# A change to a kernel

A Trainium2 kernel in raw Bass. Each change is traced through the code before it is run; then its result is given, and at the end why.

## The inputs

From the reference program:

~~~python
kernel_name = 'mk_adaln_d1_jaxref_r4_884b7f'
~~~

The reference program's inputs, by name, type and shape:

~~~text
L0_attn_x: float32 [2, 1024, 512]
L0_attn_Wq: float32 [512, 2048]
L0_attn_Wk: float32 [512, 512]
L0_attn_Wv: float32 [512, 512]
L0_attn_Wo: float32 [2048, 512]
L0_ffn_w_gate_up: float32 [4096, 512]
L0_ffn_w_proj: float32 [512, 2048]
L0_c: float32 [2, 512]
L0_wmod: float32 [512, 3072]
~~~

## The kernel

This version passes the check below. Parts that the changes do not touch are left out, as marked.

~~~python
from contextlib import ExitStack
import concourse.bass as bass
import numpy as np
from concourse import mybir
ALU = mybir.AluOpType
ACT = mybir.ActivationFunctionType
AX = mybir.AxisListType
F32 = mybir.dt.float32
F32R = mybir.dt.float32r
BF16 = mybir.dt.bfloat16
P = 128
B, S, E = 2, 1024, 512
T = B * S
H, KVH, D = 32, 8, 64
GQ = H // KVH
HID = 4 * E
QG = 64
CT = E // P
NCH = T // 512
ST = S // P
# ... lines 21 to 34 left out
    def __init__(self, eng, sem, base=0):
        self.eng, self.sem, self.base, self.n = eng, sem, base, 0
# ... lines 37 to 51 left out
def prologue(nc, x, c, wmod, ident_in, gates_dram, ident, modT, hT_hi, hT_lo, prefetch):
    with ExitStack() as ctx:
        sb = lambda n, s, d: ctx.enter_context(nc.sbuf_tensor(n, s, d))
        sem = lambda n: ctx.enter_context(nc.semaphore(n))
# ... lines 56 to 69 left out
        ps = ctx.enter_context(nc.psum_tensor("ps_a", [P, 8, 512], F32))
# ... lines 71 to 75 left out
        gate_in = sem("a_gate_in")
        silu_done, c_turned, cs_ready = sem("a_silu"), sem("a_cT"), sem("a_cs")
        mod_done, gates_mm, modT_done, gates_done, gates_out = (
            sem("a_mod"), sem("a_gmm"), sem("a_modT"), sem("a_gates"), sem("a_gout"))
        graw_copied = sem("a_graw")
        link_dve, var_ready, sqrt_done = sem("a_link"), sem("a_var"), sem("a_sqrt")
        xn_ready, tr_done, h_ready, split_done = sem("a_xn"), sem("a_tr"), sem("a_h"), sem("a_split")
        block = ctx.enter_context(nc.Block())
        def modulate(act, n):
            b = n * B // NCH
            cols = slice(512 * n, 512 * n + 512)
            if n == 0:
                act.wait_ge(modT_done, 2)
            for k in range(CT):
# ... lines 90 to 95 left out
                act.activation(hT_hi[:, k, cols], h, ACT.Identity, bias=bias, scale=scale).then_inc(h_ready, 1)
        @block.sync
        def _(sp):
            sp.dma_start(c_rows[:], c.rearrange("b (k p) -> (b k) p", p=P)).then_inc(c_in, 16)
            sp.dma_start(ident[:], ident_in).then_inc(id_in, 16)
# ... lines 101 to 117 left out
            for v in range(2):
                for n in range(NCH):
                    sp.dma_start(gates_dram[v, n:n + 1, :], graw[n * B // NCH:n * B // NCH + 1, v, :]).then_inc(gates_out, 16)
            sp.wait_ge(gates_out, 16 * 2 * NCH)
# ... lines 122 to 132 left out
        def _(dve):
# ... lines 134 to 153 left out
            def split(n):
                cols = slice(512 * n, 512 * n + 512)
# ... lines 156 to 165 left out
            dve.tensor_copy(cs[:], ps[:, C_BANK, 0:B * CT]).then_inc(cs_ready, 1)
# ... lines 167 to 181 left out
            dve.tensor_copy(graw[:], ps[0:B, 6:8, :]).then_inc(graw_copied, 1)
# ... lines 183 to 186 left out
            dve.scalar_tensor_tensor(out=graw[:], in0=graw[:], scalar=0.25, in1=gsgn[:], op0=ALU.max,
                                     op1=ALU.mult).then_inc(gates_done, 1)
        @block.tensor
        def _(pe):
# ... lines 191 to 215 left out
            pe.transpose(ps[:, C_BANK, 0:B * CT], cs_rows[:], ident[0:B * CT, 0:B * CT]).then_inc(c_turned, 1)
# ... lines 217 to 228 left out
BIG = [7, 6, 5, 4]
TILES = [(p, i, j) for p in range(4) for i in (BIG[p], 7 - BIG[p]) for j in range(i + 1)]
NT = len(TILES)
PAIRS = 8
LAG = 2
P_RING = 3
S_BANK, T_BANK, O_BANK, X_BANK = 0, 4, 6, 7
ROWS = [(0, 0), (0, 1), (0, 2), (0, 3), (1, 0), (1, 1), (1, 2), (1, 3)]
# ... lines 237 to 247 left out
DEN_COLS = 32
# ... lines 249 to 253 left out
class Events:
    def __init__(self, sem, amounts, here):
        self.sem, self.per = sem, sum(amounts)
        self.upto = [sum(amounts[:n + 1]) for n in range(len(amounts))]
        self.early = self.per - sum(amounts[:here]) if here is not None else 0
    def await_(self, eng, g, n):
        n, more = n % len(self.upto), n // len(self.upto)
        value = g * self.per + (self.upto[n] + self.early + more * self.per)
        if not (isinstance(value, int) and value <= 0):
            eng.wait_ge(self.sem, value)
WN = GQ * D + 2 * D
def load_weights(sp, wq, wk, wv, w_raw, w_in, g):
    for w, at, n in ((wq, 0, GQ * D), (wk, GQ * D, D), (wv, GQ * D + D, D)):
        src = w.rearrange("(k p) (g n) -> g p k n", p=P, g=KVH)
        sp.dma_start(w_raw[:, :, at:at + n], src[bass.ds(g, 1)].rearrange("g p k n -> (g p) k n")).then_inc(w_in, 16)
def attention(nc, wq, wk, wv, w_gu, w_p, consts_in, w_in, w_raw, cos, sin, mask, ident, hT_hi, hT_lo, ot_dram, rden_dram,
              tern_gu, tern_p):
    with ExitStack() as ctx:
        sb = lambda n, s, d: ctx.enter_context(nc.sbuf_tensor(n, s, d))
        sem = lambda n: ctx.enter_context(nc.semaphore("b_" + n))
# ... lines 274 to 280 left out
        q_hl = sb("q_hl", [P, GQ, S], F32R)
        k_hh = sb("k_hh", [P, B, S], F32R)
        k_l0 = sb("k_l0", [P, B, S], F32R)
        v_hl = sb("v_hl", [P, B, ST, P], F32R)
        p_32 = sb("p_32", [P, 2, GQ, 9 * P], F32)
        p_hi = sb("p_hi", [P, P_RING, 512], F32R)
# ... lines 287 to 293 stand in the diff
        rd_turned = sb("rd_turned", [P, 2, DEN_COLS], F32)
        wf = sb("wf", [P, UW], F32)
        w_abs = sb("w_abs", [P, UW], BF16)
# ... lines 297 to 300 left out
        above = sb("above", [P, NG], F32)
        ps = ctx.enter_context(nc.psum_tensor("ps_b", [P, 8, 512], F32))
        consts_ready, pads_ready, k_scaled, whi_ready, w_ready = [sem(n) for n in (
# ... lines 304 to 317 stand in the diff
        rows_s = Events(s_ready, [1] * RB, RB - ROWS_BEFORE)
# ... lines 319 to 326 stand in the diff
        V = [n for n, x in enumerate(X_USES) if x[0] == "v"]
        V_HERE = len([n for n in V if n < X_HERE])
        kv_vt, kv_lo = [Events(s, [1] * len(KV), KV_HERE) for s in (vt_ready, k_ready)]
        kv_hi = Events(khi_ready, [2] * len(KV), KV_HERE)
        v_high = Events(vhi_ready, [1] * len(V), V_HERE)
# ... lines 332 to 335 left out
        buf_swap = [Events(swapped[i], [32 if X_USES[n][0] == "kv" else 64 for n in BUF[i]], BUF_HERE[i]) for i in range(2)]
        buf_sum = [Events(rotated[i], [1] * len(BUF[i]), BUF_HERE[i]) for i in range(2)]
        q_high = [Events(qhi_ready[i], [1] * len(QBUF[i]), QBUF_HERE[i]) for i in range(2)]
        q_low = [Events(qlo_ready[i], [1] * len(QBUF[i]), QBUF_HERE[i]) for i in range(2)]
        q_place = [Events(q_placed[i], [64] * len(QBUF[i]), QBUF_HERE[i]) for i in range(2)]
        pairs_rd, pairs_flip = [Events(s, [1] * PAIRS, None) for s in (rd_ready, rd_flipped)]
        pairs_out = Events(rd_out, [64] * PAIRS, None)
        units_in, units_out = [Events(s, [16] * UNITS, None) for s in (wf_in, tern_out)]
        units_abs, units_sign, units_sum, units_scale, units_above, units_picked, units_hat, units_dif, units_mag, units_tern = [
            Events(s, [1] * UNITS, None) for s in (abs_ready, sign_ready, gsum_ready, gscale_ready, above_ready, picked, hat_ready,
                                                   dif_ready, mag_ready, tern_ready)]
        splits_in = Events(w_in, [48], 0)
        splits_scaled, splits_hi, splits_lo = [Events(s, [1], 0) for s in (k_scaled, whi_ready, w_ready)]
        half = [slice(0, D), slice(D, P)]
        class Body:
# ... lines 351 to 354 left out
            def rows(self, T, delay):
                out = []
                for r in range(RB):
                    at = r // 8 * 9 + ROW_AT[r % 8] + delay
                    ranges = (-1, KVH - 2) if r // 8 == PAIRS - 1 else (0, KVH - 1)
# ... lines 360 to 377 left out
            def pairs(self, T, delay):
                return [(self.g - back if back else self.g, n) for n in range(PAIRS) for back in range(2)
                        if 9 * n + delay - STEPS * back == T and self.holds(back, 0, KVH - 1)]
# ... lines 381 to 383 left out
            def blocks(self, T, delay):
                out = []
                for n in range(2 * PAIRS):
                    end = 9 * (n // 2) + (8 if n % 2 else BIG[n // 2 % 4])
                    for back in range(2):
                        if end + delay - STEPS * back == T and self.holds(back, 0, KVH - 1):
                            out.append((self.g - back if back else self.g, n))
                return out
# ... lines 392 to 405 left out
        def tile_of(T):
            p, i, j = TILES[T % NT]
            big = i == BIG[p]
            return T // NT, p % 2, i, j, (j if big else BIG[p] + 1 + j), 2 * (T // 9) + (0 if big else 1)
        def row_of(r):
            pair, k = divmod(r, 8)
# ... lines 412 to 425 left out
        def unit_of(g, u, gu, down):
            if u < 4:
                return gu[bass.ds(g, 1), u].rearrange("g p d -> (g p) d")
            return down[bass.ds(g, 1), u - 4].rearrange("g p r h -> (g p) r h")
# ... lines 430 to 433 left out
            return q[:, 0:4:3, :] if kind == "qx" else q[:, 1:3, :]
        def kv_cols(part):
            return slice(part * 512, part * 512 + 512)
# ... lines 437 to 442 stand in the diff
                blocks_o.await_(sp, g, n)
                sp.dma_start(o_low[:, n % 2, :], o_sb[D:P, n % 2, :]).then_inc(o_shifted[n % 2], 16)
            def store(g, n):
                pair, small = divmod(n, 2)
# ... lines 447 to 453 stand in the diff
                uses_done.await_(sp, g, n)
                for i in range(2 if kind == "kv" else 4):
                    sp.dma_start(rot_x[32 * i:32 * i + 32, buf, :],
                                 rot_s[32 * (i ^ 1):32 * (i ^ 1) + 32, buf, :]).then_inc(swapped[buf], 16)
            def place(g, n):
                kind, unit, hp, _ = X_USES[n]
                buf = buf_of(n)
                q_low[buf].await_(sp, g, QBUF[buf].index(n))
                for h in range(2):
                    for at, src in ((half[0], rot_s), (half[1], rot_x)):
# ... lines 464 to 478 stand in the diff
                sp.dma_start(to, unit_tile(u, w_hat)).then_inc(tern_out, 16)
            def step(body, T):
                for g, n in body.blocks(T, LAG + 1):
                    shift(g, n)
                for g, n, _ in body.uses(T, 5, kinds=("kv", "qx", "qy")):
# ... lines 484 to 498 stand in the diff
                    sp.wait_ge(w_ready, body.g + 1)
                    load_weights(sp, wq, wk, wv, w_raw, w_in, body.g + 1)
# ... lines 501 to 506 stand in the diff
            pe.wait_ge(consts_ready, 2)
            pe.wait_ge(pads_ready, 2)
            def await_x(g, n):
# ... lines 510 to 512 left out
            def project(g, n, k):
# ... lines 514 to 518 left out
                at = GQ * D if kind == "kv" else part * P
                w = slice(at, at + P)
# ... lines 521 to 560 left out
            def turn(g, T):
                unit, parity, i, j, column, block_ = tile_of(T)
# ... lines 563 to 569 left out
            def values(g, T):
                unit, parity, i, j, column, block_ = tile_of(T)
# ... lines 572 to 574 left out
                if j == 0:
                    blocks_o.await_(pe, g, block_ - 1)
# ... lines 577 to 595 left out
        def _(act):
            gu_g = w_gu.rearrange("(g u p) d -> g u p d", g=KVH, p=P)
            wp_g = w_p.rearrange("(u r p) (g h) -> g u p r h", u=2, p=P, g=KVH)
            act.wait_ge(consts_in, 48)
            act.copy(ident_r[:], ident[:]).then_inc(consts_ready, 1)
# ... lines 601 to 605 left out
            def copy_out(g, n):
                pair, small = divmod(n, 2)
                tiles_pv.await_(act, g, 9 * pair + (8 if small else BIG[pair % 4]))
                blocks_out[n % 2].await_(act, g, n // 2 - 1)
                act.copy(o_sb[:, n % 2, :], ps[:, O_BANK, :]).then_inc(o_copied, 1)
            def exponentials(g, r):
                unit, parity, i, h, column, k = row_of(r)
                rows_m.await_(act, g, r)
# ... lines 614 to 620 stand in the diff
                    k_cols = w_raw[:, :, GQ * D:GQ * D + D]
                    act.activation(k_cols, k_cols, ACT.Copy, scale=D ** -0.5).then_inc(k_scaled, 1)
                    splits_scaled.await_(act, body.g, 0)
# ... lines 624 to 627 left out
                for g, n in body.blocks(T, LAG):
                    copy_out(g, n)
                for g, r in body.rows(T, 1):
                    exponentials(g, r)
                for g, n, _ in body.uses(T, 4, kinds=("kv",)):
# ... lines 633 to 635 left out
                    act.copy(rot_c[D:P, buf, :], ps[D:P, X_BANK, :]).then_inc(vt_ready, 1)
                for g, n, _ in body.uses(T, 1, kinds=("v",)):
# ... lines 638 to 640 left out
                    act.copy(v_hl[:, unit, :, 0:D],
                             ps[:, X_BANK, :].rearrange("p (t d) -> p t d", d=D)).then_inc(vhi_ready, 1)
                for g, n, _ in body.uses(T, 8, kinds=("kv",)):
# ... lines 644 to 646 left out
                    for rows in half:
                        act.copy(k_hh[rows, unit, kv_cols(part)], rot_c[0:D, part, :]).then_inc(khi_ready, 1)
# ... lines 649 to 662 left out
        def _(dve):
# ... lines 664 to 675 left out
            def rotary_products(g, n):
# ... lines 677 to 679 left out
                rows = D if kind == "kv" else P
                if kind == "kv":
                    out = [r[0:rows, buf, :] for r in (rot_c, rot_s)]
                    src = ps[0:rows, X_BANK, :]
                    by = [t[0:rows, kv_cols(part)] for t in (cos, sin)]
                else:
                    out = [r[:, buf, :].rearrange("p (q c) -> p q c", q=2) for r in (rot_c, rot_s)]
                    src = ps[:, X_BANK, :].rearrange("p (q c) -> p q c", q=2)
                    by = [quarters(t[:], kind) for t in (cos, sin)]
                dve.tensor_tensor(out[0], src, by[0], ALU.mult)
                dve.tensor_tensor(out[1], src, by[1], ALU.mult).then_inc(x_used, 1)
            def step(body, T):
# ... lines 692 to 694 left out
                for g, r in body.rows(T, 1):
                    maximum(g, r)
                for g, n, _ in body.uses(T, 1, kinds=("v",)):
                    unit = X_USES[n][1]
                    v_high.await_(dve, g, V.index(n))
                    dve.tensor_tensor(v_hl[:, unit, :, D:P], ps[:, X_BANK, :].rearrange("p (t d) -> p t d", d=D),
                                      v_hl[:, unit, :, 0:D].bitcast(F32), ALU.subtract).then_inc(x_used, 1)
                for g, t in body.tile(T, 0):
                    low(g, t)
                for g, n in body.pairs(T, 0):
                    rows_p.await_(dve, g, 8 * n - 1)
                    dve.reciprocal(rd[:, n % 2, 0:len(ROWS)], den[:, n % 2, :]).then_inc(rd_ready, 1)
                for g, n in body.pairs(T, 1):
                    pairs_rd.await_(dve, g, n)
                    pairs_out.await_(dve, g, n - 2)
                    dve.transpose(rd_turned[:, n % 2, :], rd[:, n % 2, :]).then_inc(rd_flipped, 1)
                for g, u in body.units(T, 4):
                    units_abs.await_(dve, g, u)
                    dve.tensor_reduce(gsum[:], w_abs[:].rearrange("p (g e) -> p g e", e=QG), AX.X,
                                      ALU.add).then_inc(gsum_ready, 1)
                for g, u in body.units(T, 5):
                    units_sum.await_(dve, g, u)
                    dve.tensor_scalar(gscale[:], gsum[:], 1.0 / QG, 1e-8, ALU.mult, ALU.max).then_inc(gscale_ready, 1)
                for g, u in body.units(T, 6):
                    units_scale.await_(dve, g, u)
                    dve.tensor_scalar(above[:], gscale[:], ROUND_HALF, None, ALU.mult).then_inc(above_ready, 1)
                for g, u in body.units(T, 7):
                    units_above.await_(dve, g, u)
                    units_out.await_(dve, g, u - 1)
                    dve.tensor_tensor(w_hat[:].rearrange("p (g e) -> p g e", e=QG), w_abs[:].rearrange("p (g e) -> p g e", e=QG),
                                      above[:].unsqueeze(2).broadcast_to([P, NG, QG]), ALU.is_gt).then_inc(picked, 1)
# ... lines 726 to 730 left out
        def _(pool):
            pool.memset(k_l0[D:P, :, :].bitcast(F32), 0.0).then_inc(pads_ready, 1)
            pool.wait_ge(pads_ready, 1)
            pool.memset(rd[:], 1.0).then_inc(pads_ready, 1)
            def step(body, T):
                for g, n in body.blocks(T, LAG + 3):
# ... lines 737 to 746 stand in the diff
                    pool.tensor_tensor(rot_c[0:rows, buf, :], rot_c[0:rows, buf, :], rot_x[0:rows, buf, :],
                                       ALU.add).then_inc(rotated[buf], 1)
                for g, n, _ in body.uses(T, 8, kinds=("kv",)):
                    _, unit, part, _ = X_USES[n]
                    kv_hi.await_(pool, g, KV.index(n))
                    pool.tensor_tensor(k_l0[0:D, unit, kv_cols(part)], rot_c[0:D, part, :],
                                       k_hh[0:D, unit, kv_cols(part)].bitcast(F32), ALU.subtract).then_inc(k_ready, 1)
# ... lines 754 to 759 left out
                for g, u in body.units(T, 8):
                    units_picked.await_(pool, g, u)
                    hat = w_hat[:].rearrange("p (g e) -> p g e", e=QG)
                    pool.tensor_tensor(hat, hat, gscale[:].unsqueeze(2).broadcast_to([P, NG, QG]), ALU.mult).then_inc(hat_ready, 1)
# ... lines 764 to 769 left out
                for g, u in body.units(T, 11):
                    units_mag.await_(pool, g, u)
                    units_sign.await_(pool, g, u)
                    pool.tensor_tensor(w_hat[:], w_hat[:], w_sign[:], ALU.mult).then_inc(tern_ready, 1)
            bodies(pool, step)
KT = H * D // P
MT = HID // P
HALF = 256
HT = HALF // P
PIECE = 4
PH = KT // PIECE
NPC = 2 * PH
RING = 2
O_RING = 4
# ... lines 784 to 796 stand in the diff
        free = sb("free", [P, 1], F32)
        w_tern = sb("w_tern_c", [P, 2, 1024], BF16)
        ident_b = sb("ident_b", [P, P], BF16)
        ps = ctx.enter_context(nc.psum_tensor("ps_c", [P, 2, HT, 512], F32))
        ps_t = ctx.enter_context(nc.psum_tensor("ps_t", [P, 2, 1024], BF16))
        wo_hi_ready, wo_ready, ohi_ready, olo_ready, piece_done, y_used, x2_ready = [sem("c_" + n) for n in (
            "wo_hi", "wo", "ohi", "olo", "piece_done", "y_used", "x2_ready")]
# ... lines 804 to 809 stand in the diff
            body(0, True)
            with eng.Fori(1, NCH) as n:
                body(n, False)
        @block.sync
        def _(sp):
            def load_wo(i):
                sp.dma_start(wo_raw[:, i % 2], wo[2 * i * P:2 * (i + 1) * P, :].rearrange("(k p) n -> p k n", p=P)).then_inc(wo_in[i % 2], 16)
# ... lines 817 to 822 stand in the diff
            def load_piece(n, s):
# ... lines 824 to 829 stand in the diff
                    dst = w_tern[:, u % 2].rearrange("p (r d) -> p r d", r=2)
                else:
                    src = wp_n[bass.ds(n, 1), :, u - GU_TERNS, :].rearrange("n p h -> (n p) h")
                    dst = w_tern[:, u % 2]
                sp.dma_start(dst, src).then_inc(tern_in[u % 2], 16)
            def body(n, first):
                for s in range(NPC):
                    i, p = divmod(s, PH)
                    if not (first and s < O_RING):
                        sp.wait_ge(olo_ready, n * NPC + (s + 1 - O_RING))
                    load_piece(n, s)
                    if s in TERN_AT:
                        u = TERN_AT.index(s)
                        if not (first and u < 2):
                            sp.wait_ge(turned, n * TERNS + (u - 1))
                        load_tern(n, u)
                    if first and s < PH - 1:
                        for j in (2 * s + 2, 2 * s + 3):
                            sp.wait_ge(wo_ready, j - 1)
                            load_wo(j)
                    if s == NPC - 1 or (s == PH - 1 and not first):
                        store(n, 0 if s > PH else 1)
            def store(n, i):
                n_ = n if i == 0 else n - 1
                sp.wait_ge(x2_ready, 2 * n + (1 if i == 0 else 0))
                sp.dma_start(x2_n[bass.ds(n_, 1), :, i].rearrange("n p t e -> (n p) t e"), x2[:, i]).then_inc(x2_out[i], 16)
            chunks(sp, body)
            store(NCH, 1)
            for i in range(2):
                sp.wait_ge(x2_out[i], 16 * (NCH + i))
        @block.tensor
        def _(pe):
            def body(n, first):
                for s in range(NPC):
                    i, p = divmod(s, PH)
                    if first and i == 0:
                        pe.wait_ge(wo_ready, 2 * (p + 1))
                    pe.wait_ge(olo_ready, n * NPC + (s + 1))
                    if p == 0 and not first:
                        pe.wait_ge(y_used, 2 * n + (i - 1))
                    for t in range(HT):
                        for k in range(PIECE):
                            hi = o_hi[:, s % RING, k, t * P:(t + 1) * P]
                            lo = o_lo[:, s % RING, k, t * P:(t + 1) * P]
                            kk = p * PIECE + k
                            pe.matmul(ps[:, i, t, :], hi, wo_hi[:, kk, :], start=(kk == 0), stop=False)
                            pe.matmul(ps[:, i, t, :], hi, wo_lo[:, kk, :], start=False, stop=False)
                            ins = pe.matmul(ps[:, i, t, :], lo, wo_hi[:, kk, :], start=False, stop=(kk == KT - 1))
                    ins.then_inc(piece_done, 1)
                    if s - TURN_LAG in TERN_AT:
                        turn(n, first, TERN_AT.index(s - TURN_LAG))
            def turn(n, first, unit):
# ... lines 882 to 888 left out
            chunks(pe, body)
        @block.scalar
        def _(act):
            act.copy(ident_b[:], ident[:]).then_inc(id_ready, 1)
            def output_weights(i):
                act.wait_ge(wo_in[i % 2], 16 * (i // 2 + 1))
                act.copy(wo_hi[:, 2 * i:2 * i + 2, :], wo_raw[:, i % 2]).then_inc(wo_hi_ready, 1)
            def body(n, first):
                for s in range(NPC):
# ... lines 898 to 904 stand in the diff
                    if s - COPY_LAG in TERN_AT:
                        copy_turned(n, TERN_AT.index(s - COPY_LAG))
                    if s % PH == 1:
                        load_rows(n, first, s // PH)
            x_n = x.rearrange("(n i t p) e -> n p i t e", n=NCH, i=2, p=P)
            def load_rows(n, first, i):
                if not first:
                    act.wait_ge(x2_ready, 2 * n + (i - 1))
                act.dma_start(ga[:, i], gates_dram[0, bass.ds(n, 1), :].broadcast_to([P, E])).then_inc(ga_in[i], 16)
                act.dma_start(xt[:, i], x_n[bass.ds(n, 1), :, i].rearrange("n p t e -> (n p) t e")).then_inc(x_in[i], 16)
            def copy_turned(n, unit):
                act.wait_ge(turned, n * TERNS + (unit + 1))
                if unit < GU_TERNS:
                    dst = gu_b.rearrange("p (n v r h c) -> p n v r h c", n=NCH, v=2, r=2, h=2)
                    dst = dst[:, bass.ds(n, 1), unit % 2, :, unit // 2].rearrange("p n r c -> p (n r) c")
                    src = ps_t[:, unit % 2, :].rearrange("p (r c) -> p r c", r=2)
                else:
                    j0 = (unit - GU_TERNS) * 8
                    dst = wp_b.rearrange("p (m n c) -> p n m c", m=MT, n=NCH)
                    dst = dst[:, bass.ds(n, 1), j0:j0 + 8, :].rearrange("p n m c -> p (n m) c")
                    src = ps_t[:, unit % 2, :].rearrange("p (m c) -> p m c", m=8)
                act.copy(dst, src).then_inc(tern_out, 1)
            chunks(act, body)
# ... lines 928 to 933 stand in the diff
                dve.wait_ge(wo_hi_ready, i + 1)
                dve.tensor_tensor(wo_lo[:, 2 * i:2 * i + 2, :], wo_raw[:, i % 2], wo_hi[:, 2 * i:2 * i + 2, :].bitcast(F32),
                                  ALU.subtract).then_inc(wo_ready, 1)
            def add_residual(n, first, i):
# ... lines 938 to 942 left out
                dve.wait_ge(piece_done, n_ * NPC + (i + 1) * PH)
                dve.tensor_tensor(x2[:, i], ps[:, i], ga[:, i].unsqueeze(1).broadcast_to([P, HT, E]), ALU.mult).then_inc(y_used, 1)
                dve.wait_ge(y_used, 2 * n_ + (i + 1))
                dve.tensor_tensor(x2[:, i], x2[:, i], xt[:, i], ALU.add).then_inc(x2_ready, 1)
            def body(n, first):
                for s in range(NPC):
                    if first and s < PH:
                        output_weights(2 * s)
                        output_weights(2 * s + 1)
                    dve.wait_ge(ohi_ready, n * NPC + (s + 1))
                    dve.tensor_tensor(o_lo[:, s % RING], o_raw[:, s % O_RING], o_hi[:, s % RING].bitcast(F32),
                                      ALU.subtract).then_inc(olo_ready, 1)
                    if s == PH:
                        add_residual(n, first, 0)
                    elif s == 0 and not first:
                        add_residual(n, False, 1)
# ... lines 959 to 961 left out
def feed_forward(nc, x2_dram, gates_dram, out, ident, modT, gu_bf, wp_bf, gu_f, wp_f):
    with ExitStack() as ctx:
        sb = lambda n, s, d: ctx.enter_context(nc.sbuf_tensor(n, s, d))
        sem = lambda n: ctx.enter_context(nc.semaphore(n))
        gu = gu_f.rearrange("p (m h k c) -> p m h k c", m=MT, h=2, k=CT)
        wp = wp_f.rearrange("p (m e) -> p m e", m=MT)
        gu_b = gu_bf.rearrange("p (m h k c) -> p m h k c", m=MT, h=2, k=CT)
        wp_b = wp_bf.rearrange("p (m e) -> p m e", m=MT)
# ... lines 970 to 992 left out
        ps = ctx.enter_context(nc.psum_tensor("ps_d", [P, 8, 512], F32))
        Y_BANK, G_BANK = 0, 4
        (gu_saved, wp_saved, gu_ready, wp_ready, gb_in, link_ln, link_rms, var_ready, sqrt_done, xn_ready, tr_done, h32_ready,
         h_split, h_ready, gate_ready, up_ready, sg_ready, a_ready, ahi_ready, alo_ready, used, sq_ready, ssq_ready,
         ssq_turned, rms_ready, rms_sqrt, mod_spread, mod_picked, y_used, out_ready, out_done, one_ready) = [
             sem("d_" + n) for n in (
# ... lines 999 to 1001 left out
        x2_in = [sem("d_x2_in0"), sem("d_x2_in1")]
        block = ctx.enter_context(nc.Block())
        def chunks(eng, body):
            body(0, 0, True, False)
            with eng.Fori(0, (NCH - 2) // 2) as i:
                body(2 * i + 1, 1, False, False)
                body(2 * i + 2, 0, False, False)
            body(NCH - 1, (NCH - 1) % 2, False, True)
# ... lines 1010 to 1012 left out
        def _(sp):
            x2_n = x2_dram.rearrange("(n t p) e -> n p t e", n=NCH, p=P)
            out_n = out.rearrange("(n t p) e -> n p t e", n=NCH, p=P)
            def load_x2(n, parity):
                sp.dma_start(x2[:, parity], x2_n[bass.ds(n, 1)].rearrange("n p t e -> (n p) t e")).then_inc(x2_in[parity], 16)
            def load_gb(n):
                sp.dma_start(gb[:], gates_dram[1, bass.ds(n, 1), :].broadcast_to([P, E])).then_inc(gb_in, 16)
            def store(n):
                sp.wait_ge(out_ready, n)
                sp.dma_start(out_n[bass.ds(n - 1, 1)].rearrange("n p t e -> (n p) t e"), y[:]).then_inc(out_done, 16)
            def body(n, parity, first, last):
                if not first:
                    store(n)
                if not last:
                    load_x2(n + 1, 1 - parity)
                load_gb(n)
# ... lines 1029 to 1031 left out
            sp.wait_ge(out_done, 16 * (NCH + 1))
        @block.tensor
        def _(pe):
            def down(n, first, m):
# ... lines 1036 to 1038 left out
                for t in range(4):
                    if m == 0 and not first:
                        pe.wait_ge(y_used, 4 * n + (t - 3))
                    cols = slice(t * P, (t + 1) * P)
# ... lines 1043 to 1059 left out
            def body(n, parity, first, last):
                for m in range(MT):
                    bank = G_BANK + 2 * (m % 2)
                    if m == PREP_AT and not last:
                        turn_rows(n + 1, True)
                    if m in (PREP_AT, PREP_AT + 1) and not last:
                        pe.wait_ge(h32_ready, (n + 1) * CT + 2 * (m - PREP_AT + 1))
                    if first:
                        pe.wait_ge(gu_ready, m + 1)
                    if m == 1 and not first:
                        pe.wait_ge(rms_ready, n)
                    elif not (first and m < 2):
                        pe.wait_ge(a_ready, n * MT + (m - 1))
                    for half, ready in ((0, gate_ready), (1, up_ready)):
                        for k in range(CT):
                            if m == 0 and half == 0:
                                pe.wait_ge(h_ready, CT * n + (k + 1))
                            pe.matmul(ps[:, bank + half, :], gu[:, m, half, k, :], h_hi[:, parity, k, :], start=(k == 0), stop=False)
                            i = pe.matmul(ps[:, bank + half, :], gu[:, m, half, k, :], h_lo[:, parity, k, :], start=False, stop=(k == CT - 1))
                        i.then_inc(ready, 1)
                    if m:
                        down(n, first, m - 1)
                    elif not first:
                        sum_squares(n)
                down(n, first, MT - 1)
# ... lines 1085 to 1098 left out
        def _(act):
# ... lines 1100 to 1102 left out
            def weights(m):
                if m == 0:
                    act.copy(gu_last[:], gu_b[:, MT - 1]).then_inc(gu_saved, 1)
# ... lines 1106 to 1109 left out
                act.copy(gu[:, m], gu_last[:] if m == MT - 1 else gu_b[:, m]).then_inc(gu_ready, 1)
# ... lines 1111 to 1114 left out
            def body(n, parity, first, last):
                for m in range(MT):
                    if m == 1 and not first:
                        rms_root(n)
                    if m == PREP_AT - 1 and not last:
                        ln_root(act, n + 1)
                    if m == PREP_AT and not last:
                        modulate(act, n + 1)
                    if first and m + 2 < MT:
                        weights(m + 2)
                    act.wait_ge(gate_ready, n * MT + (m + 1))
                    if not (first and m < 2):
                        act.wait_ge(a_ready, n * MT + (m - 1))
                    act.activation(sg[:, m % 2, :], ps[:, G_BANK + 2 * (m % 2), :], ACT.Silu).then_inc(sg_ready, 1)
                    act.wait_ge(a_ready, n * MT + (m + 1))
                    if not (first and m < 2):
                        act.wait_ge(used, n * MT + (m - 1))
                    act.copy(a_hi[:, m % 2, :], a_32[:, m % 2, :]).then_inc(ahi_ready, 1)
# ... lines 1133 to 1135 left out
        def _(pool):
            pool.memset(ones[:], 1.0).then_inc(one_ready, 1)
            pool.memset(free[:], 0.0).then_inc(out_done, 16)
            def body(n, parity, first, last):
                for m in range(MT):
                    pool.wait_ge(a_ready, n * MT + (m + 1))
                    if m == 0:
                        if not first:
                            pool.wait_ge(ssq_turned, n)
                        pool.tensor_tensor(ssq[:], a_32[:, 0, :], a_32[:, 0, :], ALU.mult).then_inc(ssq_ready, 1)
                    else:
                        pool.wait_ge(ssq_ready, n * MT + m)
                        pool.tensor_tensor(sq[:], a_32[:, m % 2, :], a_32[:, m % 2, :], ALU.mult).then_inc(sq_ready, 1)
                        pool.wait_ge(sq_ready, n * (MT - 1) + m)
                        pool.tensor_tensor(ssq[:], ssq[:], sq[:], ALU.add).then_inc(ssq_ready, 1)
            chunks(pool, body)
        @block.vector
        def _(dve):
            LN_LINKS, RMS_LINKS = 8 + 5, 5
            def statistics(n, parity, first):
                chain = Chain(dve, link_ln, n * LN_LINKS)
                dve.wait_ge(x2_in[parity], loads(n, parity))
# ... lines 1158 to 1162 left out
                dve.tensor_copy(modc[:].unsqueeze(1), mod_n[:, bass.ds(n, 1)]).then_inc(mod_picked, 1)
# ... lines 1164 to 1173 left out
            def split(n, parity, k):
                dve.wait_ge(h32_ready, n * CT + (k + 1))
                dve.tensor_copy(h_hi[:, parity, k, :], xn[:, k, :]).then_inc(h_split, 1)
                dve.wait_ge(h_split, n * CT + (k + 1))
                dve.tensor_tensor(h_lo[:, parity, k, :], xn[:, k, :], h_hi[:, parity, k, :].bitcast(F32), ALU.subtract).then_inc(h_ready, 1)
            def finish(n, between):
                dve.wait_ge(ssq_turned, n)
                dve.tensor_scalar(var[:, 1], ps[:, G_BANK + 2, 0:4], 1.0 / HID, RMS_EPS, ALU.mult, ALU.add).then_inc(rms_ready, 1)
# ... lines 1182 to 1187 left out
                for t in range(4):
                    dve.scalar_tensor_tensor(out=y[:, t, :], in0=ps[:, Y_BANK + t, :], scalar=rstd[:, 1, t:t + 1],
                                             in1=gb[:], op0=ALU.mult, op1=ALU.mult).then_inc(y_used, 1)
            def add_residual(n, parity):
                dve.wait_ge(y_used, 4 * n)
                dve.tensor_tensor(y[:], y[:], x2[:, parity], ALU.add).then_inc(out_ready, 1)
            def weights(m):
                if m == 0:
                    dve.tensor_copy(wp_last[:], wp_b[:, MT - 1]).then_inc(wp_saved, 1)
# ... lines 1197 to 1200 left out
                dve.tensor_copy(wp[:, m], wp_last[:] if m == MT - 1 else wp_b[:, m]).then_inc(wp_ready, 1)
            def body(n, parity, first, last):
                def low(m):
                    dve.wait_ge(ahi_ready, n * MT + (m + 1))
                    dve.tensor_tensor(a_lo[:, m % 2, :], a_32[:, m % 2, :], a_hi[:, m % 2, :].bitcast(F32),
                                      ALU.subtract).then_inc(alo_ready, 1)
                for m in range(MT):
                    if first:
                        weights(m)
                    if m > 1 or (m == 1 and first):
                        low(m - 1)
                    dve.wait_ge(sg_ready, n * MT + (m + 1))
                    dve.wait_ge(up_ready, n * MT + (m + 1))
                    if not (first and m < 2):
                        dve.wait_ge(ssq_ready, n * MT + (m - 1))
                    dve.tensor_tensor(a_32[:, m % 2, :], ps[:, G_BANK + 2 * (m % 2) + 1, :], sg[:, m % 2, :],
                                      ALU.mult).then_inc(a_ready, 1)
                    if m == 0 and not first:
                        finish(n, lambda: low(0))
                    if m == 1 and not first:
                        add_residual(n, 1 - parity)
                    if m == PREP_AT - 3 and not last:
                        statistics(n + 1, 1 - parity, False)
                    if m == PREP_AT - 2 and not last:
                        normalise(n + 1, 1 - parity)
                    if PREP_AT <= m < PREP_AT + CT and not last:
                        split(n + 1, 1 - parity, m - PREP_AT)
                low(MT - 1)
            for n in range(NCH):
                i = dve.tensor_copy(mod_n[:, n], modT[:, 2:4, :, n * B // NCH])
# ... lines 1231 to 1236 left out
            chunks(dve, body)
            finish(NCH, lambda: None)
            add_residual(NCH, (NCH - 1) % 2)
def transformer_block(nc, x, wq, wk, wv, wo, w_gu, w_p, c, wmod, cos_in, sin_in, mask_in, ident_in, out):
    rows = x.rearrange("b s e -> (b s) e")
    out_rows = out.rearrange("b s e -> (b s) e")
    dram = lambda n, s, d: nc.dram_tensor(n, s, d).ap()
# ... lines 1244 to 1250 stand in the diff
    x2_dram = dram("residual", (D + T, E), F32)[D:, :]
    with ExitStack() as outer:
        ident = outer.enter_context(nc.sbuf_tensor("ident", [P, P], F32))
        modT = outer.enter_context(nc.sbuf_tensor("modT", [P, 4, CT, B], F32))
        with ExitStack() as ctx:
# ... lines 1256 to 1262 left out
            def prefetch(sp):
                load_weights(sp, wq, wk, wv, w_raw, w_in, 0)
                for dst, src in ((cos, cos_in), (sin, sin_in), (mask, mask_in)):
                    sp.dma_start(dst[:], src).then_inc(consts_in, 16)
            prologue(nc, rows, c, wmod, ident_in, gates_dram, ident, modT, hT_hi, hT_lo, prefetch)
            attention(nc, wq, wk, wv, w_gu, w_p, consts_in, w_in, w_raw, cos, sin, mask, ident, hT_hi, hT_lo, ot_dram,
                      rden_dram, tern_gu, tern_p)
        with ExitStack() as ctx:
            sb = lambda n, s, d: ctx.enter_context(nc.sbuf_tensor(n, s, d))
            wo_lo = sb("wo_lo", [P, KT, E], F32R)
            gu_b = sb("gu_b", [P, CT * 2 * HID], BF16)
# ... lines 1274 to 1280 stand in the diff
        feed_forward(nc, x2_dram, gates_dram, out_rows, ident, modT, gu_b, wp_b, gu, wp)
INPUTS = ["L0_attn_x", "L0_attn_Wq", "L0_attn_Wk", "L0_attn_Wv", "L0_attn_Wo", "L0_ffn_w_gate_up", "L0_ffn_w_proj",
          "L0_c", "L0_wmod"]
def kernel(**inputs):
# ... lines 1285 to 1294 left out
    out = nc.dram_tensor("out", (B, S, E), F32, kind="ExternalOutput").ap()
# ... lines 1296 to 1298 left out
~~~

## The check

Each version is built for the chip and then run in the instruction-level simulator with its race detector on. The run must end, and the outputs must be finite and agree with the reference within bounds. A version can fail by a data race, a semaphore race, a deadlock, NaN or inf, wrong values, a read of memory that it has not written, or a refusal by the build. The simulator fills memory that was never written with NaN and refuses most reads of bytes that still belong to an earlier tile. The race detector takes semaphore waits and drains, with what follows from them, as order. Queue order serves between TensorE's matmuls and transposes, except in the row-tile case below; on another engine it does not order a compute instruction's write after an earlier compute instruction's read, whatever the distance. It also counts as data races, when nothing orders them, two engines on one PSUM bank and 32-partition quadrant, reads included; two matmuls from different row tiles of one tiling mode into one bank and quadrant; and two Pool instructions in which different Q7 cores both read or both write the same 16 partitions, the cores being counted from each operand's start partition. A wait on an engine's compute instruction covers its earlier compute instructions. Most reads of SBUF or PSUM bytes last written under another tensor's name are refused, padding included.

## Change 1, to the kernel above

~~~diff
--- before.py
+++ after.py
@@ -287,7 +287,6 @@
         p_lo = sb("p_lo", [P, P_RING, 512], F32R)
         o_sb = sb("o_sb", [P, 2, 512], F32)
         o_low = sb("o_low", [D, 2, 512], F32)
-        rd_all = sb("rd_all", [D, 512], F32)
         negm = sb("negm", [P, len(ROWS)], F32)
         den = sb("den", [P, 2, len(ROWS)], F32)
         rd = sb("rd_b", [P, 2, DEN_COLS], F32)
@@ -304,14 +303,13 @@
             "consts_ready", "pads_ready", "k_scaled", "whi_ready", "w_ready")]
         s_ready, max_ready, p_ready, t_ready, phi_ready, plo_ready, pv_done = [sem(n) for n in (
             "s_ready", "max_ready", "p_ready", "t_ready", "phi_ready", "plo_ready", "pv_done")]
-        o_copied, o_added, o_scaled = sem("o_copied"), sem("o_added"), sem("o_scaled")
+        o_copied, o_added = sem("o_copied"), sem("o_added")
         o_shifted, o_out = [[sem("%s%d" % (n, i)) for i in range(2)] for n in ("o_shifted", "o_out")]
         x_ready, x_used, vt_ready, khi_ready, k_ready, vhi_ready = [sem(n) for n in (
             "x_ready", "x_used", "vt_ready", "khi_ready", "k_ready", "vhi_ready")]
         swapped, rotated, qhi_ready, qlo_ready, q_placed = [[sem("%s%d" % (n, i)) for i in range(2)] for n in (
             "swapped", "rotated", "qhi_ready", "qlo_ready", "q_placed")]
         rd_ready, rd_flipped, rd_out = [sem(n) for n in ("rd_ready", "rd_flipped", "rd_out")]
-        rd_in = [sem("rd_in%d" % i) for i in range(2)]
         wf_in, abs_ready, sign_ready, gsum_ready, gscale_ready, above_ready, picked, hat_ready, dif_ready, mag_ready, tern_ready, tern_out = [
             sem("t_" + n) for n in ("in", "abs", "sign", "gsum", "gscale", "above", "picked", "hat", "dif", "mag", "tern", "out")]
         block = ctx.enter_context(nc.Block())
@@ -319,8 +317,8 @@
         rows_m = Events(max_ready, [1] * RB, RB - ROWS_BEFORE)
         rows_p = Events(p_ready, [1] * RB, RB - ROWS_BEFORE)
         tiles_t, tiles_hi, tiles_lo, tiles_pv = [Events(s, [1] * STEPS, None) for s in (t_ready, phi_ready, plo_ready, pv_done)]
-        blocks_o, blocks_a, blocks_s = [Events(s, [1] * (2 * PAIRS), None) for s in (o_copied, o_added, o_scaled)]
-        blocks_shift, blocks_rd, blocks_out = [[Events(s, [16] * PAIRS, None) for s in pair] for pair in (o_shifted, rd_in, o_out)]
+        blocks_o, blocks_a = [Events(s, [1] * (2 * PAIRS), None) for s in (o_copied, o_added)]
+        blocks_shift, blocks_out = [[Events(s, [16] * PAIRS, None) for s in pair] for pair in (o_shifted, o_out)]
         uses_x, uses_done = [Events(s, [1] * X_BODY, X_HERE) for s in (x_ready, x_used)]
         KV = [n for n, x in enumerate(X_USES) if x[0] == "kv"]
         KV_HERE = len([n for n in KV if n < X_HERE])
@@ -437,6 +435,7 @@
         @block.sync
         def _(sp):
             ot_g = ot_dram.rearrange("(g h d) t -> g d h t", g=KVH, h=GQ)
+            rden_g = rden_dram.rearrange("(u i) (g h) q -> g u i h q", u=B, g=KVH)
             tern_gu_g = tern_gu.rearrange("(g u p) d -> g u p d", g=KVH, p=P)
             tern_p_g = tern_p.rearrange("(u r p) (g h) -> g u p r h", u=2, p=P, g=KVH)
             def shift(g, n):
@@ -447,7 +446,7 @@
                 i = 7 - BIG[pair % 4] if small else BIG[pair % 4]
                 cols = slice(pair // 4 * S + i * P, pair // 4 * S + i * P + P)
                 to = ot_g[bass.ds(g, 1), :, :, cols].rearrange("g d h t -> (g d) h t")
-                blocks_s.await_(sp, g, n)
+                blocks_a.await_(sp, g, n)
                 sp.dma_start(to, o_sb[0:D, n % 2, :].rearrange("d (h t) -> d h t", h=GQ)).then_inc(o_out[n % 2], 16)
             def swap(g, n):
                 kind, buf = X_USES[n][0], buf_of(n)
@@ -464,15 +463,13 @@
                         sp.dma_start(as_f32(quarters(q_hl[at, 2 * hp + h, :], kind)),
                                      src[half[h], buf, :].rearrange("p (q c) -> p q c", q=2)).then_inc(q_placed[buf], 16)
             def save_den(g, n):
+                big = BIG[n % 4]
                 pairs_flip.await_(sp, g, n)
                 for b in range(P // DEN_COLS):
-                    rows = slice(DEN_COLS * b, DEN_COLS * b + DEN_COLS)
-                    sp.dma_start(rden_dram[n % 2, :, rows], rd_turned[rows.start:rows.start + len(ROWS), n % 2, :]).then_inc(rd_out, 16)
-            def spread_den(g, n):
-                if n % 2 == 0:
-                    pairs_out.await_(sp, g, n // 2)
-                row = rden_dram[n // 2 % 2, GQ * (n % 2):GQ * (n % 2) + GQ, :].rearrange("(o h) q -> o (h q)", o=1)
-                sp.dma_start(rd_all[:], row.broadcast_to([D, GQ * P])).then_inc(rd_in[n % 2], 16)
+                    cols = slice(DEN_COLS * b, DEN_COLS * b + DEN_COLS)
+                    to = rden_g[bass.ds(g, 1), n // 4, 7 - big:big + 1:2 * big - 7, :, cols]
+                    sp.dma_start(to.rearrange("g i h q -> (g i) h q"),
+                                 rd_turned[cols.start:cols.start + len(ROWS), n % 2, :]).then_inc(rd_out, 16)
             def store_unit(g, u):
                 to = unit_of(g, u, tern_gu_g, tern_p_g)
                 units_tern.await_(sp, g, u)
@@ -484,15 +481,10 @@
                     swap(g, n)
                 for g, n, _ in body.uses(T, 10, kinds=("qx", "qy")):
                     place(g, n)
-                for g, n in body.blocks(T, LAG + 5):
+                for g, n in body.blocks(T, LAG + 4):
                     store(g, n)
                 for g, n in body.pairs(T, 2):
                     save_den(g, n)
-                for g, n in body.pairs(T, 6):
-                    spread_den(g, 2 * n)
-                for g, n in body.blocks(T, LAG + 5):
-                    if n % 2 == 0:
-                        spread_den(g, n + 1)
                 for g, u in body.units(T, 12):
                     store_unit(g, u)
                 if T == W_LOAD and body.holds(0, 0, KVH - 2):
@@ -501,6 +493,7 @@
             bodies(sp, step)
             for n in range(2):
                 sp.wait_ge(o_out[n], 16 * PAIRS * KVH)
+            sp.wait_ge(rd_out, 64 * PAIRS * KVH)
             sp.wait_ge(tern_out, 16 * UNITS * KVH)
         @block.tensor
         def _(pe):
@@ -614,7 +607,7 @@
                 nk = (i + 1) * P
                 s = ps[:, S_BANK:S_BANK + 4, :].rearrange("p b c -> p (b c)")[:, ROW_BANK[k] * 512:ROW_BANK[k] * 512 + nk]
                 act.activation(p_32[:, parity, h, column * P:column * P + nk], s, ACT.Exp, bias=negm[:, k:k + 1], scale=1.0,
-                               accum_out=den[:, parity, k:k + 1]).then_inc(p_ready, 1)
+                               accum_out=den[:, parity, (k + GQ) % 8:(k + GQ) % 8 + 1]).then_inc(p_ready, 1)
             def step(body, T):
                 if body.split(T, W_HIGH):
                     splits_in.await_(act, body.g, 0)
@@ -737,10 +730,6 @@
                     blocks_shift[n % 2].await_(pool, g, n // 2)
                     pool.tensor_tensor(o_sb[0:D, n % 2, :], o_sb[0:D, n % 2, :], o_low[:, n % 2, :],
                                        ALU.add).then_inc(o_added, 1)
-                for g, n in body.blocks(T, LAG + 4):
-                    blocks_a.await_(pool, g, n)
-                    blocks_rd[n % 2].await_(pool, g, n // 2)
-                    pool.tensor_tensor(o_sb[0:D, n % 2, :], o_sb[0:D, n % 2, :], rd_all[:], ALU.mult).then_inc(o_scaled, 1)
                 for g, n, _ in body.uses(T, 6, kinds=("kv", "qx", "qy")):
                     rows, buf = D if X_USES[n][0] == "kv" else P, buf_of(n)
                     buf_swap[buf].await_(pool, g, BUF[buf].index(n))
@@ -784,13 +773,14 @@
 TERN_AT = (0, 1, 2, 3, 4, 5)
 TURN_LAG, COPY_LAG = 1, 2
 TERNS, GU_TERNS = 6, 4
-def project_outputs(nc, x, wo, tern_gu, tern_p, ot_dram, gates_dram, x2_dram, ident, wo_lo, o_hi, o_lo, gu_b, wp_b):
+def project_outputs(nc, x, wo, tern_gu, tern_p, ot_dram, rden_dram, gates_dram, x2_dram, ident, wo_lo, o_hi, o_lo, gu_b, wp_b):
     with ExitStack() as ctx:
         sb = lambda n, s, d: ctx.enter_context(nc.sbuf_tensor(n, s, d))
         sem = lambda n: ctx.enter_context(nc.semaphore(n))
         wo_raw = sb("wo_raw", [P, 2, 2, E], F32)
         wo_hi = sb("wo_hi", [P, KT, E], F32R)
         o_raw = sb("o_raw", [P, O_RING, PIECE, HALF], F32)
+        o_by = sb("o_by", [P, O_RING, PIECE, HALF], F32)
         ga = sb("ga", [P, 2, E], F32)
         xt = sb("xt_c", [P, 2, HT, E], F32)
         x2 = sb("x2_c", [P, 2, HT, E], F32)
@@ -804,6 +794,8 @@
         wo_in, tern_in, ga_in, x_in, x2_out = [[sem("c_%s%d" % (n, i)) for i in range(2)] for n in (
             "wo_in", "tern_in", "ga_in", "x_in", "x2_out")]
         o_in = [sem("c_o_in%d" % i) for i in range(O_RING)]
+        by_in = [sem("c_by_in%d" % i) for i in range(O_RING)]
+        o_divided = sem("c_o_divided")
         turned, tern_out, id_ready = [sem("c_" + n) for n in ("turned", "tern_out", "id")]
         block = ctx.enter_context(nc.Block())
         def chunks(eng, body):
@@ -817,6 +809,7 @@
             load_wo(0)
             load_wo(1)
             ot_n = ot_dram.rearrange("(k p) (n i t) -> n p i k t", p=P, n=NCH, i=2)
+            by_n = rden_dram.rearrange("(n i b) (k o) q -> n i o k b q", n=NCH, i=2, o=2)
             x2_n = x2_dram.rearrange("(n i t p) e -> n p i t e", n=NCH, i=2, p=P)
             gu_n = tern_gu.rearrange("(h n v r p) d -> n p h v r d", h=2, n=NCH, v=2, p=P)
             wp_n = tern_p.rearrange("(n p) (j h) -> n p j h", p=P, j=2)
@@ -824,6 +817,11 @@
                 i, p = divmod(s, PH)
                 k = slice(p * PIECE, (p + 1) * PIECE)
                 sp.dma_start(o_raw[:, s % O_RING], ot_n[bass.ds(n, 1), :, i, k].rearrange("n p k t -> (n p) k t")).then_inc(o_in[s % O_RING], 16)
+                for o in range(2):
+                    src = by_n[bass.ds(n, 1), i, o, k]
+                    for b in range(HT):
+                        sp.dma_start(o_by[D * o:D * o + D, s % O_RING, :, b * P:b * P + P],
+                                     src[:, :, b].broadcast_to([D, PIECE, P])).then_inc(by_in[s % O_RING], 16)
             def load_tern(n, u):
                 if u < GU_TERNS:
                     src = gu_n[bass.ds(n, 1), :, u // 2, u % 2].rearrange("n p r d -> (n p) r d")
@@ -898,7 +896,7 @@
                     if first and s < PH:
                         output_weights(2 * s)
                         output_weights(2 * s + 1)
-                    act.wait_ge(o_in[s % O_RING], n * (16 * NPC // O_RING) + 16 * (s // O_RING + 1))
+                    act.wait_ge(o_divided, n * NPC + (s + 1))
                     if not (first and s < RING):
                         act.wait_ge(piece_done, n * NPC + (s + 1 - RING))
                     act.copy(o_hi[:, s % RING], o_raw[:, s % O_RING]).then_inc(ohi_ready, 1)
@@ -928,6 +926,13 @@
         @block.gpsimd
         def _(pool):
             pool.memset(free[:], 0.0).then_inc(x2_out[1], 16)
+            def body(n, first):
+                for s in range(NPC):
+                    slot, turn = s % O_RING, s // O_RING + 1
+                    pool.wait_ge(o_in[slot], n * (16 * NPC // O_RING) + 16 * turn)
+                    pool.wait_ge(by_in[slot], n * (64 * NPC // O_RING) + 64 * turn)
+                    pool.tensor_tensor(o_raw[:, slot], o_raw[:, slot], o_by[:, slot], ALU.mult).then_inc(o_divided, 1)
+            chunks(pool, body)
         @block.vector
         def _(dve):
             def output_weights(i):
@@ -1244,7 +1249,7 @@
     gates_dram = dram("gates", (2, NCH, E), F32)
     attention_out = dram("attention_out", (P + H * D, T), F32)
     ot_dram = attention_out[P:, :]
-    rden_dram = dram("reciprocals", (2, len(ROWS), P), F32)
+    rden_dram = dram("reciprocals", (ST + T // P, H, P), F32)[ST:]
     ternary = dram("ternary", (P + 2 * HID, E), BF16)
     tern_gu = ternary[P:, :]
     tern_p = dram("ternary_down", (P + E, HID), BF16)[P:, :]
@@ -1274,7 +1279,7 @@
             o_hi = sb("o_hi", [P, RING, PIECE, HALF], F32R)
             o_lo = sb("o_lo", [P, RING, PIECE, HALF], F32R)
             wp_b = sb("wp_b", [P, MT * E], BF16)
-            project_outputs(nc, rows, wo, tern_gu, tern_p, ot_dram, gates_dram, x2_dram, ident,
+            project_outputs(nc, rows, wo, tern_gu, tern_p, ot_dram, rden_dram, gates_dram, x2_dram, ident,
                             wo_lo, o_hi, o_lo, gu_b, wp_b)
         gu = outer.enter_context(nc.sbuf_tensor("gu", [P, CT * 2 * HID], F32R))
         wp = outer.enter_context(nc.sbuf_tensor("wp", [P, MT * E], F32R))
~~~

### Trace

1. The diff, hunk by hunk.
- `rd_all` removed (SBUF, 2 KiB per partition).
- `o_scaled` and `rd_in` removed, with `blocks_s` and `blocks_rd`.
- `rden_g` view added on SP. `store` waits on `blocks_a`, and moves from LAG+5 to LAG+4.
- `save_den` writes into a large DRAM tensor. `spread_den` and both its calls are removed.
- A final SP wait on `rd_out` is added.
- `accum_out` goes to column `(k + GQ) % 8` of `den`.
- The Pool multiply by `rd_all` is removed.
- `project_outputs` gains `rden_dram`, `o_by`, `by_in[4]`, `o_divided`, four reciprocal DMAs per piece and a Pool multiply. ACT waits on `o_divided`.
- `rden_dram` becomes (24, 32, 128), cut to its last 16 rows.

2. Does the column swap match the DRAM order? Before, `spread_den` took rows `GQ * (n % 2)` for block n, and `store` calls n % 2 == 0 the big block, so k = 0..3 is big. Now k = 0..3 lands in columns 4..7 and k = 4..7 in columns 0..3. The slice `7 - big:big + 1:2 * big - 7` gives 0,7 for big = 7, then 1,6, then 2,5, then 3,4: small first, big second. The two agree. `den` is fully written either way (eight distinct columns), so `reciprocal` reads only written bytes.

3. Is the address right? `"(u i) (g h) q"` with u = 2, g = 8 on (16, 32, 128) gives i = 8, h = 4. Pair n uses u = n // 4. The destination is (2, 4, 32), 256 elements; the source is 8 partitions by 32 columns, also 256, in the same walk order: partition 4*i' + h. On the SBUF side partitions come from dim 0 alone. The element counts agree, though the shapes are split differently; no printed line shows the builder refusing that, so no fault is drawn from it.

4. `o_sb` after the lost multiply. `copy_out` awaits `blocks_out[n % 2]` at n//2 - 1, the store awaits `blocks_a`, and the add awaits `blocks_shift`. Thus the store reads after the add, and ACT rewrites both halves after the store has landed. `o_low` of slot n % 2 is rewritten by a shift that follows `copy_out` n, which follows store n-2, which follows add n-2. That chain is whole without `blocks_s`.

5. Which waits went with `spread_den`? For even n it held `pairs_out.await_(sp, g, n // 2)`. It was called as `spread_den(g, 2 * n)` at `pairs(T, 6)`, so on SP at step 9n+6 the queue stopped until all 64 increments of pair n had come. Only afterwards, at 9(n+1)+2, did SP issue the four DMAs of pair n+1. So just one pair's `rd_out` increments were ever outstanding. This wait is now gone. The other user of the semaphore stays: on DVE `pairs_out.await_(dve, g, n - 2)` before `dve.transpose(rd_turned[:, n % 2, :], ...)`.

6. Values by hand, g = 0. Each pair gives 4 × 16 = 64.
- n = 0, n = 1: targets at or below 0, no order needed.
- SP issues pair 0 at T = 2 after `rd_flipped` 1, and pair 1 at T = 11 after `rd_flipped` 2.
- n = 2, T = 19: DVE waits for `rd_out >= 64`, meant as "pair 0 saved". Pairs 0 and 1 have both been issued, up to 128 increments.
- Middle, n = 5: target 64 × 4 = 256, meant as pairs 0..3. Pair 4 has been issued at T = 38 with no SP wait on pair 3.
- Last, g = 7, n = 7: target 64 × (56 + 6) = 3968, with pair 6 of that group also in flight.

7. Does something else order pair 1's DMAs after pair 0's completion? `save_den(1)` waits only on `pairs_flip` 1. Transpose 1 awaits pair -1, which is nothing. The other printed SP waits in `step` are on `blocks_o`, `blocks_a`, `uses_done`, `q_low`, `units_tern` and `w_ready`, all counting engine work. In the printed lines `rd_out` is awaited only by the DVE and by the new wait at the very end of SP. Pool's `blocks_rd` wait, which once depended on the spread, is gone too. Nothing in print supplies the order.

8. Does sharing the SP queue help? The Trainium skill's "DMA: Bandwidth & Descriptors" says that completion is not FIFO per issuing engine, and that two DMAs in flight on one semaphore can fill each other's count; it asks for one semaphore per in-flight slot. Pair 0 may still lack one engine's increment while pair 1 supplies it, and `rd_out >= 64` passes. So different increments can meet the same wait. The consequence is that the wait by itself no longer shows that the DMAs of pair 0 have read `rd_turned[:, 0, :]` before transpose 2 writes it. The distance of some nine steps makes the event unlikely in time but is not order.

9. Stage three, briefly. `by_n` splits 16 row blocks as n = 4, i = 2, b = 2 and 32 heads as k = 16, o = 2; partitions D*o..D*o+63 of `ot_n` hold head 2k+o. `src[:, :, b]` is [1, 4, 128], broadcast to [64, 4, 128]. Two halves by two b cover all of `o_by[:, slot]`.

10. Its semaphores. `by_in[slot]` gets 64 per piece; NPC = 8, so two turns per chunk: the Pool target is n*128 + 64*turn. A slot is reloaded after `olo_ready` for the piece four earlier, which follows `ohi_ready`, then `o_divided`, then the full 64. Only one fill per semaphore is outstanding, unlike `rd_out`. The in-place Pool multiply takes aligned SBUF operands, and ACT waits for it. DVE reads `o_raw` after `ohi_ready`, which carries the order.

11. Space. `o_by` adds 16 KiB; the visible tensors of this stage sum to about 193 KiB against about 208 KiB usable. DRAM reads of `rden_dram` follow the final `rd_out` wait of 64*8*8 = 4096, an exact total.

12. Weighing. The arithmetic and the new pipeline hold. The one hole is structural and present in every schedule: the DVE wait on `rd_out` for pair n-2 while pair n-1's DMAs, unordered against pair n-2's, increment the same semaphore. The wait itself is met before the overwrite it guards, so a semaphore race is expected as the first report, with an `rd_turned` data race at most second. The split shape of the `save_den` DMA is a lesser risk.

Verdict before the run: it fails with a semaphore race (chance of passing: 8 in 100).

### Result

The version failed with a semaphore race.

~~~text
SemaphoreRace: DVE (I-7215) waits for semaphore $161 b_rd_out >= 64, which can be met by SP (I-547) (incremented it to 16), SP (I-548) (incremented it to 32), SP (I-549) (incremented it to 48), SP (I-550) (incremented it to 64) and also by SP (I-563) (incremented it to 80), SP (I-564) (incremented it to 96), SP (I-565) (incremented it to 112), SP (I-566) (incremented it to 128): on hardware the wait may pass after either.
~~~

## Trying a fix

Steps 5 to 8 found this fault: SP I-547 to I-550 are pair 0's DMAs, SP I-563 to I-566 pair 1's, and DVE I-7215 is transpose 2's wait. `save_den` must await pair n - 1, which keeps one counting semaphore enough.

~~~diff
--- before.py
+++ after.py
@@ -466,4 +466,5 @@
                 big = BIG[n % 4]
                 pairs_flip.await_(sp, g, n)
+                pairs_out.await_(sp, g, n - 1)
                 for b in range(P // DEN_COLS):
                     cols = slice(DEN_COLS * b, DEN_COLS * b + DEN_COLS)
~~~

Pair 1's increments now follow a wait on SP for `rd_out >= 64`, hence all increments that DVE counts. For n = 0 the target is 512 * g, the total of the groups before, and at g = 0 no wait is emitted. SP awaits only DMAs it has already issued, so no deadlock arises; the final 4096 stands. The remaining risk is a fault in the third stage's `o_by` path that this race hid. Chance of passing: 88 in 100.

The patched version passed the check.

The run confirms that the one line closes the race and that the rest of the change passes, though not on a chip. The patch cures the fault but orders more than needed: SP holds its queue until pair n - 1 has landed. "`save_den` must await pair n - 1" is too strong: a semaphore for each `n % 2`, with its waits adjusted, would serve by the printed lines, since the save of pair n follows transpose n and so the wait for pair n - 2. No other printed place needs mending.

## Why change 1 failed

An increment that a wait does not count is safe if it is ordered after that wait or after the increments counted; pair n - 1's had neither order. The rule is the checker's, and the Trainium skill's DMA page says the same of a chip: two DMAs in flight on one semaphore can fill each other's count. Before, the wait in `spread_den` gave that order. Spacing in time is not order.

The trace in hindsight. The verdict before the run was right. Steps 5 to 8 decided it. Recounted: 3968 for the last pair, 4096 in all, about 193 KiB in the stage of `project_outputs`.

The patched version differs by one wait, so its pass bears out in the simulator steps 2 and 4, the split shape of step 3, the layout of step 9 and the `by_in` counts of step 10. The `rd_turned` overwrite named second was not reported by itself. Step 7 covered printed lines only; the message bears it out.

To carry over. When a change removes a wait, alone or with its consumer, check whether that wait also kept successive DMAs on one semaphore from being in flight together. If a remaining wait asks for an earlier DMA's count, a later one's increments may now meet it, unless they are ordered after that wait or after the increments that it counts.
